# A change to a kernel

A Trainium2 kernel in raw Bass. Each change is traced through the code before it is run; then its result is given, and at the end why.

## The inputs

From the reference program:

~~~python
kernel_name = 'mk_xattn_ffn_d4_seqx_r8_367e93'
~~~

The reference program's inputs, by name, type and shape:

~~~text
x: float32 [4, 512, 128]
ctx_1024: float32 [4, 77, 128]
mask_BxS2_bf1: bool [4, 77]
mask_Bx1xSxS2_fk1: float32 [4, 1, 512, 77]
mask_BxS2_bk0: bool [4, 77]
L0_xattn_Wq: float32 [128, 128]
L0_xattn_bq: float32 [128]
L0_xattn_Wk: float32 [128, 128]
L0_xattn_bk: float32 [128]
L0_xattn_Wv: float32 [128, 128]
L0_xattn_bv: float32 [128]
L0_xattn_Wo: float32 [128, 128]
L0_xattn_bo: float32 [128]
L0_ffn_Wg: float32 [128, 8]
L0_ffn_gamma: float32 [8, 128]
L0_ffn_beta: float32 [8, 128]
L0_ffn_W1: float32 [8, 128, 512]
L0_ffn_b1: float32 [8, 512]
L0_ffn_W2: float32 [8, 512, 128]
L0_ffn_b2: float32 [8, 128]
L1_xattn_ln_x_g: float32 [128]
L1_xattn_ln_x_b: float32 [128]
L1_xattn_ln_l_g: float32 [128]
L1_xattn_ln_l_b: float32 [128]
L1_xattn_qn_g: float32 [64]
L1_xattn_kn_g: float32 [64]
L1_xattn_Wq: float32 [128, 1024]
L1_xattn_Wkv: float32 [128, 2048]
L1_xattn_Wout: float32 [1024, 128]
L1_xattn_bout: float32 [128]
L1_ffn_router_w: float32 [8, 128]
L1_ffn_actor_w1: float32 [50, 128]
L1_ffn_actor_b1: float32 [50]
L1_ffn_actor_w2: float32 [6, 50]
L1_ffn_actor_b2: float32 [6]
L1_ffn_gate_w: float32 [8, 336, 128]
L1_ffn_up_w: float32 [8, 336, 128]
L1_ffn_down_w: float32 [8, 128, 336]
L2_xattn_wq: float32 [128, 128]
L2_xattn_bq: float32 [128]
L2_xattn_wk: float32 [128, 128]
L2_xattn_bk: float32 [128]
L2_xattn_wv: float32 [128, 128]
L2_xattn_bv: float32 [128]
L2_xattn_wo: float32 [128, 128]
L2_xattn_bo: float32 [128]
L2_ffn_P_w: float32 [64, 128]
L2_ffn_U1: float32 [12, 64]
L2_ffn_U2: float32 [12, 64]
L2_ffn_U3: float32 [12, 64]
L2_ffn_W1: float32 [12, 512, 128]
L2_ffn_W2: float32 [12, 128, 512]
L2_ffn_b2: float32 [12, 128]
L3_xattn_ln_gamma: float32 [128]
L3_xattn_ln_beta: float32 [128]
L3_xattn_Wq: float32 [128, 512]
L3_xattn_Wkv: float32 [128, 1024]
L3_xattn_Wout: float32 [512, 128]
L3_ffn_router_w: float32 [128, 8]
L3_ffn_router_b: float32 [8]
L3_ffn_sw1: float32 [128, 256]
L3_ffn_sb1: float32 [256]
L3_ffn_sw2: float32 [256, 128]
L3_ffn_sb2: float32 [128]
L3_ffn_rw1: float32 [8, 128, 256]
L3_ffn_rb1: float32 [8, 256]
L3_ffn_rw2: float32 [8, 256, 128]
L3_ffn_rb2: float32 [8, 128]
~~~

## The kernel

This version passes the check below. Parts that the changes do not touch are left out, as marked.

~~~python
import math
from collections import namedtuple
from contextlib import ExitStack
import concourse.bass as bass
from concourse import mybir
F32 = mybir.dt.float32
F32R = mybir.dt.float32r
U8 = mybir.dt.uint8
U32 = mybir.dt.uint32
ALU = mybir.AluOpType
ACT = mybir.ActivationFunctionType
AX = mybir.AxisListType
P = 128
BATCH, SEQ, KEYS = 4, 512, 77
TILES = BATCH * SEQ // P
TPB = SEQ // P
HALVES = 2
NORM_EPS = 1e-5
# ... lines 19 to 23 left out
ROWS = ["L0_bv", "L0_bo", "L1_bout", "L2_bv", "L2_bo", "L3f_rb", "L1f_b2"]
class Core:
    def __init__(self, nc, ctx, dram, layers):
        self.nc, self.ctx, self.dram, self.layers = nc, ctx, dram, layers
        self.ps = ctx.enter_context(nc.psum_tensor("banks", [P, 8, 512], F32))
        self.spread = {tag: nc.dram_tensor(f"spread_{tag}", (P, P), F32).ap() for tag in ("L0f", "L1f", "L3f")}
        self.resid = self.sb(ctx, "resid", [P, TILES, P])
        self.normT = self.sb(ctx, "normT", [P, TILES * P])
# ... lines 32 to 37 left out
        self.ident = self.sb(ctx, "ident", [P, P])
        self.vecs = self.sb(ctx, "vecs", [P, NVEC])
        self.rows = self.sb(ctx, "rows", [P, len(ROWS), P])
# ... lines 41 to 44 left out
        self.count12 = self.sb(ctx, "count12", [P, 12])
    def sb(self, ctx, name, shape, dt=F32):
        return ctx.enter_context(self.nc.sbuf_tensor(f"sb_{name}", shape, dt))
    def sem(self, name):
        return self.nc.alloc_semaphore(name)
# ... lines 50 to 55 left out
        at = VECS[name][0] + i
# ... lines 57 to 65 left out
    for _ in range(n):
        pe.matmul(c.ps[:, bank, 0:P], c.ident[:], c.ident[:], start=True, stop=True)
class InOrder:
    def __init__(self, eng, sem):
        self.eng, self.sem, self.n = eng, sem, 0
    def __call__(self, ins, base=0):
        self.n += 1
        ins.then_inc(self.sem, 1)
        self.eng.wait_ge(self.sem, base + self.n)
def bcast(ap, dims):
    for i, d in enumerate(dims):
        if d is not None:
# ... lines 78 to 84 stand in the diff
    early = c.ctx.enter_context(ExitStack())
    made = LatentContext(c, early)
    with nc.Block() as block:
        @block.sync
        def _(sp):
            sp.dma_start(c.resid[:], d["x"]).then_inc(x_in, 16)
            sp.dma_start(c.ctxT[:], d["ctxT"]).then_inc(loaded, 16)
            fetch.sync(sp)
            sp.dma_start(c.rows[:], d["rows"]).then_inc(loaded, 16)
            sp.wait_ge(loaded, 32)
        @block.gpsimd
        def _(pool):
# ... lines 97 to 103 left out
            pool.affine_select(out=c.ident[:], in_=c.ident[:], compare_op=ALU.not_equal, fill=1.0, base=0,
                               pattern=[[-1, P]], channel_multiplier=1)
            step(pool.affine_select(out=c.head16[:], in_=c.head16[:], compare_op=ALU.is_ge, fill=0.0, base=0,
                                    pattern=[[-8, 16]], channel_multiplier=1))
            step(pool.affine_select(out=c.head16[:], in_=c.head16[:], compare_op=ALU.is_ge, fill=0.0, base=7,
                                    pattern=[[8, 16]], channel_multiplier=-1))
            step(pool.memset(c.pairsum[0:64, 0:64], 1.0))
# ... lines 111 to 116 stand in the diff
            made.tensor(pe)
            norm.turn(pe, 0, 1)
            norm.turn(pe, 1, 2)
        @block.scalar
        def _(act):
            made.sync(act)
            act.dma_start(c.vecs[:], d["vecs"]).then_inc(vecs_in, 16)
            made.scalar(act, vecs_in)
            norm.roots(act, 0, 3)
            norm.take(act, 0, 1)
            norm.take(act, 1, 2)
# ... lines 128 to 137 left out
class Fetch:
    def __init__(self, c, tag, turn, tiles):
        self.tile, self.sem, self.loads, at = {}, {}, [], 0
        for name, shape, loads in tiles:
# ... lines 142 to 152 left out
    def sync(self, sp):
        for tile, loaded, source in self.loads:
            sp.dma_start(tile, source).then_inc(self.sem[loaded], 16)
# ... lines 156 to 163 stand in the diff
            "stats", "mean", "work", "square", "root", "inverse", "std2"))
        self.stage, self.normT, self.high, self.low = c.norm_stage, c.normT, c.norm_high, c.norm_low
        self.order, self.steps = c.sem(f"{tag}_norm_order"), 0
        self.var_ready, self.std_ready, self.staged, self.turned, self.ready, self.parted = (c.sem(f"{tag}_norm_{n}") for n in (
            "var_ready", "std_ready", "staged", "turned", "ready", "parted"))
        self.kinds = 1 if inner_eps is None else 2
    def step(self, dve, ins):
        self.steps += 1
        ins.then_inc(self.order, 1)
        dve.wait_ge(self.order, self.steps)
    def moments(self, dve, first, last):
        c, at = self.c, slice(first * TPB, last * TPB)
        for n in range(first * TPB, last * TPB):
            ins = dve.bn_stats(self.stats[:, n, :], c.resid[:, n, :])
        self.step(dve, ins)
        me, mo = self.stats[:, at, 1], self.stats[:, at, 4]
        half, gap, spread = (self.work[:, i, at] for i in range(3))
# ... lines 181 to 185 left out
        self.step(dve, dve.scalar_tensor_tensor(out=gap, in0=gap, scalar=0.25, in1=gap, op0=ALU.mult, op1=ALU.mult))
        self.step(dve, dve.tensor_tensor(spread, spread, gap, ALU.add))
        ins = dve.tensor_scalar(self.square[:, 0, at], spread, NORM_EPS, None, ALU.add)
        if self.inner_eps is not None:
            ins = dve.tensor_scalar(self.square[:, 1, at], spread, 1.0 + self.inner_eps, NORM_EPS * self.inner_eps, ALU.mult, ALU.add)
        ins.then_inc(self.var_ready, last - first)
    def roots(self, act, first, last):
        at = slice(first * TPB, last * TPB)
        act.wait_ge(self.var_ready, last)
        act.activation(self.root[:, 0:self.kinds, at], self.square[:, 0:self.kinds, at], ACT.Sqrt).then_inc(self.std_ready, last - first)
    def scales(self, dve, first, last):
        at = slice(first * TPB, last * TPB)
        dve.wait_ge(self.std_ready, last)
        self.step(dve, dve.reciprocal(self.inverse[:, 0:self.kinds, at], self.root[:, 0:self.kinds, at]))
# ... lines 200 to 216 stand in the diff
        out = self.normT[:, b * SEQ:(b + 1) * SEQ]
        if self.gain is None:
            ins = act.activation(out, self.c.ps[:, bank, :], ACT.Copy)
        else:
            ins = act.activation(out, self.c.ps[:, bank, :], ACT.Identity, bias=self.shift, scale=self.gain)
        ins.then_inc(self.ready, 1)
    def part(self, dve, b):
        self.wait(dve, b)
        at = slice(b * SEQ, (b + 1) * SEQ)
        self.step(dve, dve.tensor_copy(self.high[:, at], self.normT[:, at]))
        dve.tensor_tensor(self.low[:, at], self.normT[:, at], self.high[:, at], ALU.subtract).then_inc(self.parted, 1)
    def wait(self, eng, b=BATCH - 1):
        eng.wait_ge(self.ready, b + 1)
    def wait_parts(self, eng, b=BATCH - 1):
        eng.wait_ge(self.parted, b + 1)
# ... lines 232 to 238 stand in the diff
    GROUP = 4
    COLS = P // GROUP if FB == 1 else D
    GROUPS = H // GROUP
    PROBS = TPB
# ... lines 243 to 246 left out
    with ExitStack() as ctx:
# ... lines 248 to 265 left out
        prob, top = c.sb(ctx, f"{tag}_prob", [P, PROBS, H * KEYS]), c.sb(ctx, f"{tag}_top", [P, HALVES, H])
# ... lines 267 to 272 left out
        keep_in, order, prepared, bias_added = (c.sem(f"{tag}_{n}") for n in ("keep_in", "order", "prepared", "bias_added"))
        k_done, kT_ready, kdiag_ready, v_done, v_clear, v_ready = (c.sem(f"{tag}_{n}") for n in (
            "k_done", "kT_ready", "kdiag_ready", "v_done", "v_clear", "v_ready"))
        q_done, q_ready, scored, masked, shifted, exped = (c.sem(f"{tag}_{n}") for n in (
            "q_done", "q_ready", "scored", "masked", "shifted", "exped"))
# ... lines 278 to 282 left out
        if split:
            K_AT, V_AT, TURN = (0,), Y, 4
            BANKS = 4
# ... lines 286 to 294 left out
        with nc.Block() as block:
            @block.sync
            def _(sp):
# ... lines 298 to 303 stand in the diff
                    pool.memset(v_all[:], 0.0).then_inc(v_clear, 1)
                def low_keys(b):
                    member = c.head16[:].rearrange("p (a g) -> p g a", g=GROUP)
                    if b == 0:
                        pool.wait_ge(k_low_ready, 1)
                    pool.tensor_tensor(kdiag_low[:, b, 0].rearrange("p (g a) k -> p g a k", g=GROUP),
                                       bcast(kT_low[:, 0, b * KEYS:(b + 1) * KEYS], [GROUP, H // GROUP, None]),
                                       bcast(member, [None, None, KEYS]), ALU.mult).then_inc(kdiag_low_ready, 1)
                def low_queries(b):
                    pool.wait_ge(q_high_ready, b + 1)
                    pool.tensor_tensor(q_low[:, b % HALVES], qT[:, b % HALVES, 0, :], q_high[:, b % HALVES], ALU.subtract).then_inc(q_low_ready, 1)
                def add_bias(b):
                    at = slice(b * TPB, (b + HALVES) * TPB)
                    pool.tensor_tensor(c.resid[:, at], c.resid[:, at], bcast(c.row(f"{tag}_bo"), [HALVES * TPB, None]), ALU.add).then_inc(bias_added, 1)
# ... lines 318 to 322 left out
                def divide(n):
                    for x in range(2):
                        pool.wait_ge(summed, n * 2 + x + 1)
                        half = slice(x * HALF, (x + 1) * HALF)
                        grid = prob[:, n % PROBS, :].rearrange("p (h k) -> p h k", h=H)[:, half]
                        pool.tensor_tensor(grid, grid, bcast(rsum[:, n % PROBS, half], [None, KEYS]), ALU.mult).then_inc(normed, 1)
# ... lines 329 to 634 left out
    def __init__(self, c, ctx, tag, width, k, tiles=TILES):
        self.c, self.width, self.k, self.tiles = c, width, k, tiles
        self.top = c.sb(ctx, f"{tag}_top", [P, tiles, 8])
        self.place = c.sb(ctx, f"{tag}_place", [P, tiles, 8], U32)
        self.placef = c.sb(ctx, f"{tag}_placef", [P, tiles, 8])
        self.hit = c.sb(ctx, f"{tag}_hit", [P, tiles, width, k])
# ... lines 641 to 658 left out
    def mark(self, dve, step):
        step(dve.tensor_tensor(self.hit[:], bcast(self.c.count12[:, 0:self.width], [self.tiles, None, self.k]),
                               bcast(self.placef[:, :, 0:self.k], [None, self.width, None]), ALU.is_equal))
    def weigh(self, dve, step, weights):
        step(dve.tensor_tensor(self.hit[:], self.hit[:], bcast(weights, [None, self.width, None]), ALU.mult))
# ... lines 664 to 666 left out
    def __init__(self, c, ctx, tag, n, tiles=TILES):
        self.c, self.n = c, n
        self.lead = c.sb(ctx, f"{tag}_lead", [P, tiles])
        self.exps = c.sb(ctx, f"{tag}_exps", [P, tiles, n])
        self.shifted, self.exped = c.sem(f"{tag}_rows_shifted"), c.sem(f"{tag}_rows_exped")
    def vector(self, dve, step, rows, lead=None):
# ... lines 673 to 677 left out
    def shift(self, dve, rows, lead):
        dve.tensor_tensor(self.exps[:], rows, bcast(lead, [None, self.n]), ALU.subtract).then_inc(self.shifted, 1)
    def divide(self, dve, step):
        dve.wait_ge(self.exped, 1)
        step(dve.tensor_reduce(self.lead[:], self.exps[:], AX.X, ALU.add))
        step(dve.reciprocal(self.lead[:], self.lead[:]))
        step(dve.tensor_tensor(self.exps[:], self.exps[:], bcast(self.lead[:], [None, self.n]), ALU.mult))
    def scalar(self, act):
        act.wait_ge(self.shifted, 1)
        act.activation(self.exps[:], self.exps[:], ACT.Exp).then_inc(self.exped, 1)
class TopTwo:
    E, FIRST = 8, 0
    CHOOSE_AT, FINISH_AT = 0, 0
    def __init__(self, c, ctx, norm, fetch):
        self.c, self.norm, self.fetch = c, norm, fetch
        self.wg = fetch.tile["wg"]
        self.rows = c.sb(ctx, "L0f_rows", [P, TILES, self.E])
        self.weight = c.sb(ctx, "L0f_weight", [P, TILES, self.E])
        self.total = c.sb(ctx, "L0f_total", [P, TILES])
        self.own = c.sb(ctx, "L0f_own", [P, P])
        self.top = TopK(c, ctx, "L0f", self.E, 2)
        self.soft = Softmax(c, ctx, "L0f", 2)
        self.scored, self.order = c.sem("L0f_scored"), c.sem("L0f_route_order")
# ... lines 701 to 705 left out
    def scalar(self, act):
        self.soft.scalar(act)
    def rank(self, dve):
        c, norm = self.c, self.norm
        self.step = step = InOrder(dve, self.order)
# ... lines 711 to 715 left out
        step = self.step
        self.soft.vector(dve, step, self.top.top[:, :, 0:2], self.top.top[:, :, 0])
        self.top.spread(dve, step, self.soft.exps[:], self.weight[:])
    def finish(self, dve):
        norm, step = self.norm, self.step
        step(dve.tensor_reduce(self.total[:], self.weight[:], AX.X, ALU.add))
        step(dve.tensor_tensor(self.total[:], self.total[:], norm.inverse[:, 0, :], ALU.mult))
    def add_own(self, dve, n):
        c, norm = self.c, self.norm
# ... lines 725 to 727 left out
    E, FIRST = 8, 0
# ... lines 729 to 732 left out
        self.c, self.fetch = c, fetch
        self.wr, self.a1, self.a2 = (fetch.tile[n] for n in ("wr", "a1", "a2"))
        self.hid = c.sb(ctx, "L1f_hid", [self.HID, TILES * P])
        self.rows = c.sb(ctx, "L1f_rows", [P, TILES, self.E])
# ... lines 737 to 739 left out
        self.top = TopK(c, ctx, "L1f", self.E, self.E)
        self.pick = TopK(c, ctx, "L1f_pick", 8, 1)
        self.soft = Softmax(c, ctx, "L1f", self.E)
        self.scored, self.order = c.sem("L1f_scored"), c.sem("L1f_route_order")
        self.hid_done, self.hid_ready = c.sem("L1f_actor_done"), c.sem("L1f_actor_ready")
# ... lines 745 to 760 left out
    def scalar(self, act):
        self.soft.scalar(act)
        for b in range(BATCH):
            act.wait_ge(self.hid_done, b + 1)
            act.activation(self.hid[:, b * SEQ:(b + 1) * SEQ], self.c.ps[0:self.HID, self.BANKS[b], :], ACT.Gelu_apprx_tanh,
                           bias=self.c.vec("L1f_b1")[0:self.HID]).then_inc(self.hid_ready, 1)
    def rank(self, dve):
        c = self.c
        self.step = step = InOrder(dve, self.order)
# ... lines 770 to 775 left out
        c, step = self.c, self.step
# ... lines 777 to 782 left out
    def finish(self, dve):
        c, step = self.c, self.step
        step(dve.tensor_tensor(self.keep[:], bcast(c.count12[:, 0:self.E], [TILES, None]),
                               bcast(self.pick.placef[:, :, 0], [None, self.E]), ALU.is_le))
        step(dve.tensor_tensor(self.keep[:], self.keep[:], self.top.top[:], ALU.mult))
        self.top.spread(dve, step, self.keep[:], self.weight[:])
class TopProbs:
    E, FIRST = 9, 1
    CHOOSE_AT, FINISH_AT = 0, 0
    def __init__(self, c, ctx, norm, fetch):
        self.c, self.fetch = c, fetch
        self.wr = fetch.tile["wr"]
        self.rows = c.sb(ctx, "L3f_rows", [P, TILES, 8])
        self.weight = c.sb(ctx, "L3f_weight", [P, TILES, 8])
        self.top = TopK(c, ctx, "L3f", 8, 2)
        self.soft = Softmax(c, ctx, "L3f", 8)
        self.scored, self.order = c.sem("L3f_scored"), c.sem("L3f_route_order")
# ... lines 800 to 804 left out
    def scalar(self, act):
        self.soft.scalar(act)
    def rank(self, dve):
        c = self.c
        self.step = step = InOrder(dve, self.order)
# ... lines 810 to 817 left out
    def finish(self, dve):
        self.top.spread(dve, self.step, self.top.top[:, :, 0:2], self.weight[:])
def dense_experts(c, norm, fetch, nxt, tag, router_kind, kind, R, F, lag):
    nc, ps = c.nc, c.ps
# ... lines 822 to 824 left out
    W1, W2 = MM * F * R, F * P
    GAIN, SHIFT = W1 + F, W1 + F + 1
    func = {"relu": ACT.Relu, "gelu": ACT.Gelu, "swiglu": ACT.Silu}[kind]
    SLOTS, HBANKS, YBANKS, SIDE = lag + 1, 4 // MM, (4, 5, 6), 7
    FIRST_PART = 2 * SEQ
    with ExitStack() as ctx:
        route = router_kind(c, ctx, norm, fetch)
        E, FIRST, TURN_AT = route.E, route.FIRST, route.FINISH_AT + 1
        STEPS = E * BATCH
        w1, w2 = (fetch.tile[n] for n in ("w1", "w2"))
        b2 = None if gated else fetch.tile["b2"]
# ... lines 836 to 843 left out
        share, total = c.sb(ctx, f"{tag}_share", [P, HALVES, SEQ]), c.sb(ctx, f"{tag}_summed", [P, BATCH, SEQ])
        w_in, wide_in = [fetch.sem["first"], fetch.sem["second"]], c.pair(f"{tag}_wide_in")
        w1_parted, w2_parted, part_order, shift_done, shift_ready = (c.sem(f"{tag}_{n}") for n in (
            "w1_parted", "w2_parted", "part_order", "shift_done", "shift_ready"))
        hid_done, gate_ready, hid_read, high_ready, hid_ready, out_done, out_read, combined = (c.sem(f"{tag}_{n}") for n in (
            "hid_done", "gate_ready", "hid_read", "high_ready", "hid_ready", "out_done", "out_read", "combined"))
        routed, weight_turned, weight_ready, stored, wide_begun, back, added, weighed = (c.sem(f"{tag}_{n}") for n in (
            "routed", "weight_turned", "weight_ready", "stored", "wide_begun", "back", "added", "weighed"))
# ... lines 852 to 855 left out
        with nc.Block() as block:
# ... lines 857 to 1064 left out
            def _(dve):
# ... lines 1066 to 1124 left out
                def finish(b):
                    dve.wait_ge(back, b + 1)
                    x = c.resid[:, b * TPB:(b + 1) * TPB, :]
                    dve.tensor_tensor(x, ps[:, b, :].rearrange("p (t d) -> p t d", t=TPB), x, ALU.add).then_inc(added, 1)
# ... lines 1129 to 1141 left out
                for s in range(STEPS):
# ... lines 1143 to 1155 left out
                    if s == route.FINISH_AT:
                        route.finish(dve)
                        dve.engine_nop().then_inc(routed, 1)
# ... lines 1159 to 1162 left out
                    if s == STEPS - 2 and nxt is not None:
                        dve.wait_ge(added, 2)
                        nxt.norm.moments(dve, 0, 2)
                        nxt.norm.scales(dve, 0, 2)
# ... lines 1167 to 1172 stand in the diff
        self.c = c
        sb = lambda name, shape, dt=F32: c.sb(ctx, f"L1_{name}", shape, dt)
# ... lines 1175 to 1177 left out
        self.ones, self.all_one, self.top_wide = sb("ones", [P, P], F32R), sb("all_one", [P, 64]), sb("top_wide", [P, P])
        self.cx, self.stage = sb("cx", [KEYS, BATCH, P]), sb("cstage", [KEYS, BATCH, P])
        self.keep, self.keepT = sb("keep", [P, BATCH, KEYS], U8), sb("keepT", [KEYS, BATCH], U8)
        self.stats, self.work = sb("cstats", [KEYS, BATCH, 6]), sb("cwork", [KEYS, 6, BATCH])
        sem = lambda name: c.sem(f"L1_{name}")
        self.ctx_in, self.keep_in, self.order, self.prepared = sem("ctx_in"), sem("keep_in"), sem("corder"), sem("prepared")
        self.var_ready, self.std_ready, self.staged, self.turned, self.ready = (sem(n) for n in ("cvar_ready", "cstd_ready", "cstaged", "cturned", "ctx_ready"))
    def sync(self, sp):
        sp.dma_start(self.cx[:], self.c.dram["ctx"]).then_inc(self.ctx_in, 16)
        sp.dma_start(self.keep[:], self.c.dram["keep_L1"]).then_inc(self.keep_in, 16)
        sp.dma_start(self.keepT[:], self.c.dram["keep_L1T"]).then_inc(self.keep_in, 16)
    def gpsimd(self, pool):
        pool.memset(self.ones[:].bitcast(F32), 1.0)
        pool.memset(self.all_one[:], 1.0)
        pool.memset(self.top_wide[:], 0.0)
# ... lines 1193 to 1197 left out
    def scalar(self, act, vecs_in):
        act.wait_ge(self.var_ready, 1)
        act.activation(self.work[:, 4, :], self.work[:, 3, :], ACT.Sqrt).then_inc(self.std_ready, 1)
        act.wait_ge(vecs_in, 16)
        act.wait_ge(self.turned, 1)
        act.activation(self.cT[:], self.c.ps[:, 0, 0:BATCH * KEYS], ACT.Identity, bias=self.c.vec("L1_xb"), scale=self.c.vec("L1_xg")).then_inc(self.ready, 1)
    def vector(self, dve, vecs_in):
        step = InOrder(dve, self.order)
# ... lines 1206 to 1209 left out
        half, gap, spread, var, std, mean = (self.work[:, i, :] for i in range(6))
# ... lines 1211 to 1236 left out
def latent_attention(c, norm, fetch, nxt, made):
    nc, ps = c.nc, c.ps
    PAIRS, D, CTX = 8, 64, KEYS + 1
    CHUNKS = TPB + 1
# ... lines 1241 to 1245 left out
    for turn in range(TURNS + 1):
# ... lines 1247 to 1253 left out
    with ExitStack() as ctx:
# ... lines 1255 to 1268 left out
        probT, total = c.sb(ctx, "L1_probT", [P, CHUNKS, 2, SEQ]), c.sb(ctx, "L1_total", [P, 2, 2, SEQ])
        rsum, mixedT = fetch.tile["rsum"], c.sb(ctx, "L1_mixedT", [P, SEQ])
        w_in, out_in, w_parted, padded = (c.sem(f"L1_{n}") for n in ("w_in", "out_in", "w_parted", "padded"))
# ... lines 1272 to 1284 left out
        O, SIDE, ELSEWHERE = ps[:, 6, :], 7, {MT: None, KC: 4, NKC: 4, VC: 4, V4: 5, Y: 6, KL: 6}
# ... lines 1286 to 1308 left out
            def _(sp):
                weights = c.dram["L1_w"].rearrange("j p w f -> p j w f")
                sp.dma_start(w_more[:], weights[:, 1:, 0:2]).then_inc(w_in, 16)
                sp.dma_start(wo[:], c.dram["L1_wo"].rearrange("j p d -> p j d")).then_inc(out_in, 16)
                nxt.fetch.sync(sp)
# ... lines 1314 to 1363 left out
                def halves(out, ones_of, moving):
                    for h in range(2):
                        last = pe.matmul(out[HEAD[h]], ones_of(h), moving(h), start=True, stop=True)
                    return last
# ... lines 1368 to 1844 left out
def mixture_addressed(c, norm, fetch, nxt):
# ... lines 1846 to 1851 left out
    with ExitStack() as ctx:
# ... lines 1853 to 1878 left out
        SIDE = 6
# ... lines 1880 to 2132 left out
def program(nc, dram, out, layers=(0, 8)):
    with ExitStack() as ctx:
# ... lines 2135 to 2137 left out
        halves = lambda name, source: [(u, ("first", "second")[u], source(d[name][u])) for u in range(HALVES)]
        flat = lambda w: w.rearrange("r f d -> r (f d)")
        plain = lambda tag, blocks: [(f"w{n}", [P, blocks * P], [(None, "w", d[f"{tag}_w{n}"])]) for n in "kvq"] + [
# ... lines 2141 to 2148 stand in the diff
                     ("wr", [P, 8], [(None, "small", d["L1f_wr"])]), ("a1", [P, 50], [(None, "small", d["L1f_a1"])]), ("a2", [50, 6], [(None, "small", d["L1f_a2"])])]),
            ("L2", plain("L2", 1) + [("masks", [P, TILES, KEYS], [(None, "mask", d["L2_mask"])])]),
            ("L2f", [("pw", [P, 64], [(None, "small", d["L2f_pw"])]), ("u", [64, 36], [(None, "small", d["L2f_u"])]), ("b2", [12, P], [(None, "small", d["L2f_b2"])]),
                     ("w1", [P, HALVES, 4 * P], halves("L2f_w1", lambda w: w))]),
            ("L3", plain("L3", 4)),
# ... lines 2154 to 2162 stand in the diff
            Norm(c, "L2f", 5, split=True),
# ... lines 2164 to 2173 stand in the diff
            lambda *stage: mixture_addressed(c, *stage),
            lambda *stage: cross_attention(c, *stage, "L3", 8, 64, 64 ** -0.5, "barred"),
            lambda *stage: dense_experts(c, *stage, "L3f", TopProbs, "gelu", P, 2, 2),
# ... lines 2177 to 2186 left out
            def _(sp):
                sp.dma_start(out, c.resid[:]).then_inc(stored, 16)
                sp.wait_ge(stored, 16)
def laid_out(i):
# ... lines 2191 to 2202 left out
    rows = np.zeros((len(ROWS), P), np.float32)
    for n, k in enumerate(["L0_xattn_bv", "L0_xattn_bo", "L1_xattn_bout", "L2_xattn_bv", "L2_xattn_bo", "L3_ffn_router_b", "L1_ffn_actor_b2"]):
        rows[n, :a[k].size] = a[k]
    E = 8
    packed = lambda w, b, *more: np.concatenate([w, b.reshape(len(b), -1, P).transpose(0, 2, 1), *(m[:, :, None] for m in more)], 2)
    both = lambda n: np.concatenate([a[f"L3_ffn_s{n}"][None], a[f"L3_ffn_r{n}"]])
    ctx = a["ctx_1024"]
    got = {
# ... lines 2211 to 2215 left out
        **{f"L0_w{n}": a[f"L0_xattn_W{n}"].T for n in "qkv"}, "L0_wo": a["L0_xattn_Wo"].T[:, None],
        **{f"L2_w{n}": a[f"L2_xattn_w{n}"].T for n in "qkv"}, "L2_wo": a["L2_xattn_wo"].T[:, None],
# ... lines 2218 to 2225 stand in the diff
        "L1f_gu": np.stack([a["L1_ffn_gate_w"].transpose(0, 2, 1), a["L1_ffn_up_w"].transpose(0, 2, 1)], 2),
        "L1f_dn": a["L1_ffn_down_w"].transpose(0, 2, 1).reshape(E, 3, 112, P).transpose(0, 2, 1, 3),
# ... lines 2228 to 2236 left out
def kernel(**inputs):
# ... lines 2238 to 2241 left out
    dram = {k: nc.dram_tensor(k, v.shape, mybir.dt.from_np(v.dtype), kind="ExternalInput").ap() for k, v in arrays.items()}
# ... lines 2243 to 2246 left out
~~~

## The check

Each version is built for the chip and then run in the instruction-level simulator with its race detector on. The run must end, and the outputs must be finite and agree with the reference within bounds. A version can fail by a data race, a semaphore race, a deadlock, NaN or inf, wrong values, a read of memory that it has not written, or a refusal by the build. The simulator fills memory that was never written with NaN and refuses most reads of bytes that still belong to an earlier tile.

## Change 1, to the kernel above

~~~diff
--- before.py
+++ after.py
@@ -78,7 +78,7 @@
             ap = ap.unsqueeze(i + 1)
     shape = [ap.shape[0]] + [s if d is None else d for d, s in zip(dims, ap.shape[1:])]
     return ap.broadcast_to(shape)
-def constants(c, norm, fetch):
+def constants(c, norm, fetch, slots):
     nc, d = c.nc, c.dram
     loaded, x_in, built, vecs_in, ident_ready = c.sem("loaded"), c.sem("x_in"), c.sem("built"), c.sem("vecs_in"), c.sem("ident_ready")
     counts = c.ctx.enter_context(nc.sbuf_tensor("counts", [P, 12], mybir.dt.int32))
@@ -111,6 +111,7 @@
             step(pool.memset(c.pairsum[64:128, 64:128], 1.0))
             pool.engine_nop().then_inc(ident_ready, 1)
             made.gpsimd(pool)
+            slots.gpsimd(pool)
         @block.tensor
         def _(pe):
             pe.wait_ge(ident_ready, 1)
@@ -156,8 +157,8 @@
     def wait(self, eng, loaded):
         eng.wait_ge(self.sem[loaded], 16 * sum(load[1] == loaded for load in self.loads))
 class Norm:
-    def __init__(self, c, tag, turn, early=3, inner_eps=None, gain=None, shift=None, split=False):
-        self.early = early
+    def __init__(self, c, tag, turn, early=3, inner_eps=None, gain=None, shift=None, split=False, rows=None):
+        self.early, self.rows = early, rows
         self.c, self.split, self.inner_eps, self.gain, self.shift = c, split, inner_eps, gain, shift
         small = c.norm_small[turn % 2]
         self.stats, self.mean, self.work, self.square, self.root, self.inverse, self.std2 = (small[n] for n in (
@@ -200,17 +201,19 @@
         if self.inner_eps is not None:
             self.step(dve, dve.tensor_tensor(self.std2[:, at], self.root[:, 1, at], self.inverse[:, 0, at], ALU.mult))
     def normalise(self, dve, b):
-        if b >= HALVES:
+        if b >= HALVES and self.rows is None:
             dve.wait_ge(self.turned, b - HALVES + 1)
         for t in range(TPB):
             n = b * TPB + t
-            ins = dve.tensor_scalar(self.stage[:, b % HALVES, t, :], self.c.resid[:, n, :], self.mean[:, n:n + 1],
+            ins = dve.tensor_scalar(self.staged_tile(b, t), self.c.resid[:, n, :], self.mean[:, n:n + 1],
                                     self.inverse[:, self.kinds - 1, n:n + 1], ALU.subtract, ALU.mult)
         ins.then_inc(self.staged, 1)
+    def staged_tile(self, b, t):
+        return self.stage[:, b % HALVES, t, :] if self.rows is None else self.rows.staged(b)[:, t, :]
     def turn(self, pe, b, bank):
         pe.wait_ge(self.staged, b + 1)
         for t in range(TPB):
-            ins = pe.transpose(self.c.ps[:, bank, t * P:(t + 1) * P], self.stage[:, b % HALVES, t, :], self.c.ident[:])
+            ins = pe.transpose(self.c.ps[:, bank, t * P:(t + 1) * P], self.staged_tile(b, t), self.c.ident[:])
         ins.then_inc(self.turned, 1)
     def take(self, act, b, bank):
         act.wait_ge(self.turned, b + 1)
@@ -232,7 +235,7 @@
     def parts(self, a, e):
         return self.high[:, a:e], self.low[:, a:e]
 Following = namedtuple("Following", "norm fetch")
-def cross_attention(c, norm, fetch, nxt, tag, H, D, score_scale, mask):
+def cross_attention(c, norm, fetch, nxt, tag, H, D, score_scale, mask, slots=None):
     nc, ps = c.nc, c.ps
     FB = H * D // P
     HB = H // FB
@@ -298,6 +301,8 @@
                 if mask == "barred":
                     sp.dma_start(keep[:], c.dram[f"{tag}_mask"]).then_inc(keep_in, 16)
                 nxt.fetch.sync(sp)
+                if slots is not None:
+                    slots.sync(sp)
             @block.gpsimd
             def _(pool):
                 if biased:
@@ -1167,6 +1172,302 @@
                         nxt.norm.normalise(dve, 0)
                         nxt.norm.normalise(dve, 1)
                 finish(BATCH - 1)
+                dve.wait_ge(added, BATCH)
+SLOT = P
+BLOCKS = (2 * BATCH * SEQ + 8 * (SLOT - 1)) // SLOT
+WIDE = P + 2
+SPARE, TOKENS = BLOCKS * SLOT, BATCH * SEQ
+class Slots:
+    def __init__(self, c, ctx, fetch):
+        nc = c.nc
+        self.rows = fetch.tile["rows"]
+        self.zero = c.sb(ctx, "L0f_zero", [P, WIDE])
+        self.blocks = nc.dram_tensor("L0f_blocks", (BLOCKS * SLOT, WIDE), F32).ap()
+        self.results = nc.dram_tensor("L0f_results", (SPARE + 2 * TOKENS, P), F32).ap()
+        self.cleared = c.sem("L0f_cleared")
+    def staged(self, b):
+        return self.rows[:, b * TPB:(b + 1) * TPB, 0:P]
+    def gpsimd(self, pool):
+        pool.memset(self.zero[:], 0.0)
+    def sync(self, sp):
+        sp.dma_start(self.blocks.rearrange("(n p) w -> p n w", p=P), bcast(self.zero[:], [BLOCKS, None])).then_inc(self.cleared, 16)
+def sparse_experts(c, norm, fetch, nxt, slots):
+    nc, ps = c.nc, c.ps
+    E, F, BUFS, WBUFS, TALL = 8, 4, 4, 3, BATCH * SEQ // SLOT
+    W1, W2 = F * P + 6, F * P
+    BIAS, GAIN, SHIFT = F * P, F * P + F, F * P + F + 1
+    FACTS = F + 2
+    SCORES, RANKS, SHIFTS = 7, 6, 5
+    XBANKS, HBANKS, YBANKS, BACKS = (0, 1), (2, 3), (4, 5), (6, 7)
+    with ExitStack() as ctx:
+        I32 = mybir.dt.int32
+        sb = lambda name, shape, dt=F32: c.sb(ctx, f"L0f_{name}", shape, dt)
+        sem = lambda name: c.sem(f"L0f_{name}")
+        wg, b2 = (fetch.tile[n] for n in ("wg", "b2"))
+        w1, both = sb("w1", [P, E, W1]), sb("both", [P, WBUFS, W1 + W2])
+        rows, total, own = sb("scores", [P, TILES, E]), sb("total", [P, TILES]), sb("own", [P, P])
+        top, soft = TopK(c, ctx, "L0f", E, 2), Softmax(c, ctx, "L0f", 2)
+        before, ones = sb("before", [P, P]), sb("ones", [P, P])
+        counts = sb("counts", [P, 3, E + TILES, E])
+        counted = counts[:, 2, E:]
+        numbers, number = sb("numbers", [P, 2 * BLOCKS + TILES], I32), sb("number", [P, 2 * BLOCKS + TILES])
+        block_no, spare, token_no = number[:, 0:BLOCKS], number[:, BLOCKS:2 * BLOCKS], number[:, 2 * BLOCKS:]
+        lower, limit = sb("lower", [P, E, E]), sb("limit", [P, TALL])
+        filled, shifted = sb("filled", [P, E, TALL]), sb("shifted", [P, E, E])
+        blocks_of, begin, end = sb("blocks_of", [P, E]), sb("begin", [P, E]), sb("end", [P, E])
+        spot, chosen, slot = sb("spot", [P, TILES, E]), sb("chosen", [P, TILES, 2, E]), sb("slot", [P, TILES, 2])
+        slot_no = sb("slot_no", [P, TILES, 2], I32)
+        expert, expert_no, mine = sb("expert", [P, BLOCKS]), sb("expert_no", [P, BLOCKS], I32), sb("mine", [P, BLOCKS, E])
+        facts, facts_all, fact = sb("facts", [P, FACTS, E]), sb("facts_all", [P, BLOCKS, FACTS, E]), sb("fact", [P, BLOCKS, FACTS])
+        later_rows = sb("later_rows", [P, TILES, WIDE])
+        got = sb("got", [P, BUFS, WIDE])
+        share, dest = sb("share", [P, BLOCKS]), sb("dest", [P, BLOCKS], I32)
+        x, hid, y, out = sb("x", [P, 2, SLOT]), sb("hid", [P, 2, F, SLOT]), sb("y", [P, 2, SLOT]), sb("out", [P, BUFS, P])
+        returned = sb("returned", [P, 2, TILES, P])
+        built, numbered, w_in, copied = sem("built"), sem("numbered"), sem("w_in"), sem("copied")
+        scored, order, shift_done, counts_ready, ranked, placed, tabled, dealt = (sem(n) for n in (
+            "scored", "route_order", "shift_done", "counts_ready", "ranked", "placed", "tabled", "dealt"))
+        both_in = [sem(f"both_in{i}") for i in range(WBUFS)]
+        got_in = [sem(f"got_in{i}") for i in range(BUFS)]
+        sent = [sem(f"sent{i}") for i in range(BUFS)]
+        x_turned, x_ready, hid_done, hid_ready, noted, out_done, y_ready, back, out_ready = (sem(n) for n in (
+            "x_turned", "x_ready", "hid_done", "hid_ready", "noted", "out_done", "y_ready", "back", "out_ready"))
+        back_in, added = [sem(f"back_in{b}") for b in range(BATCH)], sem("added")
+        with nc.Block() as block:
+            @block.sync
+            def _(sp):
+                def load_both(j):
+                    if j >= WBUFS:
+                        sp.wait_ge(out_done, j - WBUFS + 1)
+                    e = sp.value_load(expert_no[0:1, j:j + 1], min_val=0, max_val=E - 1)
+                    sp.dma_start(both[:, j % WBUFS], c.dram["L0f_both"][bass.ds(e, 1)].rearrange("e p w -> p (e w)")).then_inc(both_in[j % WBUFS], 16)
+                sp.dma_start(w1[:], c.dram["L0f_both"][:, :, 0:W1].rearrange("e p w -> p e w")).then_inc(w_in, 16)
+                nxt.fetch.sync(sp)
+                sp.wait_ge(tabled, 1)
+                for j in range(WBUFS):
+                    load_both(j)
+                sp.wait_ge(dealt, 16 * 2 * TILES)
+                for j in range(BLOCKS):
+                    if j >= BUFS:
+                        sp.wait_ge(x_turned, j - BUFS + 1)
+                        sp.wait_ge(noted, j - BUFS + 1)
+                    sp.dma_start(got[:, j % BUFS], slots.blocks[j * SLOT:(j + 1) * SLOT]).then_inc(got_in[j % BUFS], 16)
+                    if j >= BUFS and j - BUFS + WBUFS < BLOCKS:
+                        load_both(j - BUFS + WBUFS)
+                for j in range(BLOCKS - BUFS + WBUFS, BLOCKS):
+                    load_both(j)
+                for i in range(BUFS):
+                    sp.wait_ge(sent[i], 16 * len(range(i, BLOCKS, BUFS)))
+                for b in range(BATCH):
+                    for k in range(2):
+                        at = SPARE + k * TOKENS + b * SEQ
+                        sp.dma_start(returned[:, k, b * TPB:(b + 1) * TPB], slots.results[at:at + SEQ].rearrange("(t p) d -> p t d", p=P)).then_inc(back_in[b], 16)
+            @block.gpsimd
+            def _(pool):
+                pool.iota(numbers[:, 0:BLOCKS], pattern=[[1, BLOCKS]], base=0, channel_multiplier=0)
+                pool.iota(numbers[:, BLOCKS:2 * BLOCKS], pattern=[[P, BLOCKS]], base=0, channel_multiplier=1)
+                pool.iota(numbers[:, 2 * BLOCKS:], pattern=[[P, TILES]], base=SPARE, channel_multiplier=1).then_inc(built, 1)
+                pool.memset(ones[:], 1.0)
+                pool.memset(before[:], 1.0).then_inc(built, 1)
+                pool.wait_ge(built, 2)
+                pool.tensor_copy(number[:], numbers[:]).then_inc(numbered, 1)
+                pool.affine_select(out=before[:], in_=before[:], compare_op=ALU.is_ge, fill=0.0, base=-1,
+                                   pattern=[[1, P]], channel_multiplier=-1).then_inc(numbered, 1)
+                pool.wait_ge(slots.cleared, 16)
+                pool.wait_ge(copied, 1)
+                pool.wait_ge(placed, 1)
+                for n in range(TILES):
+                    for k in range(2):
+                        pool.indirect_dma_start(out=slots.blocks, out_offset=bass.IndirectOffsetOnAxis(ap=slot_no[:, n, k:k + 1], axis=0),
+                                                in_=(slots.rows, later_rows)[k][:, n, :], in_offset=None).then_inc(dealt, 16)
+                for j in range(BLOCKS):
+                    pool.wait_ge(out_ready, j + 1)
+                    pool.indirect_dma_start(out=slots.results, out_offset=bass.IndirectOffsetOnAxis(ap=dest[:, j:j + 1], axis=0),
+                                            in_=out[:, j % BUFS, :], in_offset=None).then_inc(sent[j % BUFS], 16)
+            @block.tensor
+            def _(pe):
+                norm.turn(pe, 2, 0)
+                norm.turn(pe, 3, 1)
+                norm.wait(pe)
+                fetch.wait(pe, "small")
+                for n in range(TILES):
+                    last = pe.matmul(ps[:, SCORES, n * E:(n + 1) * E], c.normT[:, n * P:(n + 1) * P], wg[:], start=True, stop=True)
+                last.then_inc(scored, 1)
+                pe.wait_ge(w_in, 16)
+                for e in range(E):
+                    for f in range(F):
+                        last = pe.matmul(ps[:, SHIFTS, f * E + e:f * E + e + 1], w1[:, e, f * P:(f + 1) * P], w1[:, e, SHIFT:SHIFT + 1], start=True, stop=True)
+                last.then_inc(shift_done, 1)
+                pe.wait_ge(numbered, 2)
+                pe.wait_ge(counts_ready, 1)
+                pe.matmul(ps[:, RANKS, 0:P], before[:], counted.rearrange("p n e -> p (n e)"), start=True, stop=False)
+                pe.matmul(ps[:, RANKS, 0:P], ones[:], counts[:, 1, E - 1:E - 1 + TILES].rearrange("p n e -> p (n e)"), start=False, stop=True)
+                pe.matmul(ps[:, RANKS, P:P + E], ones[:], counts[:, 1, E - 1 + TILES, :], start=True, stop=True).then_inc(ranked, 1)
+                def turn_rows(j):
+                    pe.wait_ge(got_in[j % BUFS], 16 * (j // BUFS + 1))
+                    if j >= 2:
+                        pe.wait_ge(x_ready, j - 1)
+                    pe.transpose(ps[:, XBANKS[j % 2], 0:SLOT], got[:, j % BUFS, 0:P], c.ident[:]).then_inc(x_turned, 1)
+                def hidden(j):
+                    pe.wait_ge(x_ready, j + 1)
+                    pe.wait_ge(both_in[j % WBUFS], 16 * (j // WBUFS + 1))
+                    if j >= 2:
+                        pe.wait_ge(hid_ready, (j - 1) * F)
+                    for f in range(F):
+                        pe.matmul(ps[:, HBANKS[j % 2], f * SLOT:(f + 1) * SLOT], both[:, j % WBUFS, f * P:(f + 1) * P], x[:, j % 2, :],
+                                  start=True, stop=True).then_inc(hid_done, 1)
+                def result(j):
+                    if j >= 2:
+                        pe.wait_ge(y_ready, j - 1)
+                    for f in range(F):
+                        pe.wait_ge(hid_ready, j * F + f + 1)
+                        last = pe.matmul(ps[:, YBANKS[j % 2], 0:SLOT], both[:, j % WBUFS, W1 + f * P:W1 + (f + 1) * P], hid[:, j % 2, f, :],
+                                         start=(f == 0), stop=(f == F - 1))
+                    last.then_inc(out_done, 1)
+                def turn_result(j):
+                    pe.wait_ge(y_ready, j + 1)
+                    if j >= 2:
+                        pe.wait_ge(out_ready, j - 1)
+                    pe.transpose(ps[:, BACKS[j % 2], 0:P], y[:, j % 2, :], c.ident[:]).then_inc(back, 1)
+                turn_rows(0)
+                turn_rows(1)
+                hidden(0)
+                for j in range(BLOCKS):
+                    if j + 2 < BLOCKS:
+                        turn_rows(j + 2)
+                    if j + 1 < BLOCKS:
+                        hidden(j + 1)
+                    result(j)
+                    if j > 0:
+                        turn_result(j - 1)
+                turn_result(BLOCKS - 1)
+                nxt.norm.turn(pe, 0, 0)
+                nxt.norm.turn(pe, 1, 1)
+            @block.scalar
+            def _(act):
+                act.preload_act_table_set("sqrt_and_others")
+                norm.roots(act, norm.early, BATCH)
+                norm.take(act, 2, 0)
+                norm.take(act, 3, 1)
+                act.activation(later_rows[:, :, 0:P], slots.rows[:, :, 0:P], ACT.Copy).then_inc(copied, 1)
+                soft.scalar(act)
+                def take_rows(j):
+                    act.wait_ge(x_turned, j + 1)
+                    if j >= 2:
+                        act.wait_ge(hid_done, (j - 1) * F)
+                    act.activation(x[:, j % 2, :], ps[:, XBANKS[j % 2], 0:SLOT], ACT.Copy, scale=fact[:, j, F + 1:F + 2]).then_inc(x_ready, 1)
+                def activate(j):
+                    if j >= 2:
+                        act.wait_ge(out_done, j - 1)
+                    act.wait_ge(hid_done, (j + 1) * F)
+                    for f in range(F):
+                        act.activation(hid[:, j % 2, f, :], ps[:, HBANKS[j % 2], f * SLOT:(f + 1) * SLOT], ACT.Relu, bias=fact[:, j, f:f + 1]).then_inc(hid_ready, 1)
+                act.wait_ge(tabled, 2)
+                take_rows(0)
+                take_rows(1)
+                activate(0)
+                for j in range(BLOCKS):
+                    if j + 2 < BLOCKS:
+                        take_rows(j + 2)
+                    if j + 1 < BLOCKS:
+                        activate(j + 1)
+                act.preload_act_table_set("sqrt_and_others")
+                nxt.norm.roots(act, 0, 2)
+                nxt.norm.take(act, 0, 0)
+                nxt.norm.take(act, 1, 1)
+            @block.vector
+            def _(dve):
+                step = InOrder(dve, order)
+                norm.moments(dve, norm.early, BATCH)
+                dve.memset(counts[:], 0.0)
+                dve.tensor_tensor(lower[:], bcast(c.count12[:, 0:E], [E, None]), bcast(c.count12[:, 0:E], [None, E]), ALU.is_lt)
+                norm.scales(dve, norm.early, BATCH)
+                norm.normalise(dve, 2)
+                norm.normalise(dve, 3)
+                dve.wait_ge(numbered, 1)
+                dve.tensor_scalar(limit[:], block_no[:, 0:TALL], float(SLOT), None, ALU.mult)
+                dve.tensor_copy(slots.rows[:, :, P + 1], token_no)
+                dve.tensor_scalar(later_rows[:, :, P + 1], token_no, float(TOKENS), None, ALU.add)
+                dve.wait_ge(scored, 1)
+                step(dve.tensor_tensor(rows[:], ps[:, SCORES, 0:TILES * E].rearrange("p (n e) -> p n e", n=TILES), bcast(norm.std2[:], [None, E]), ALU.mult))
+                top.find(dve, step, rows)
+                soft.shift(dve, top.top[:, :, 0:2], top.top[:, :, 0])
+                top.mark(dve, step)
+                step(dve.tensor_reduce(counted, top.hit[:], AX.X, ALU.add))
+                for gap, old, new in ((1, 2, 0), (2, 0, 1), (4, 1, 0), (8, 0, 1)):
+                    step(dve.tensor_tensor(counts[:, new, E:], counts[:, old, E:], counts[:, old, E - gap:E - gap + TILES], ALU.add))
+                dve.engine_nop().then_inc(counts_ready, 1)
+                soft.divide(dve, step)
+                dve.tensor_copy(slots.rows[:, :, P], soft.exps[:, :, 0])
+                dve.tensor_copy(later_rows[:, :, P], soft.exps[:, :, 1])
+                dve.wait_ge(ranked, 1)
+                step(dve.tensor_tensor(filled[:], bcast(ps[:, RANKS, P:P + E], [None, TALL]), bcast(limit[:], [E, None]), ALU.is_gt))
+                step(dve.tensor_reduce(blocks_of[:], filled[:], AX.X, ALU.add))
+                step(dve.tensor_tensor(shifted[:], lower[:], bcast(blocks_of[:], [E, None]), ALU.mult))
+                step(dve.tensor_reduce(begin[:], shifted[:], AX.X, ALU.add))
+                step(dve.scalar_tensor_tensor(out=spot[:], in0=bcast(begin[:], [TILES, None]), scalar=float(SLOT),
+                                              in1=ps[:, RANKS, 0:P].rearrange("p (n e) -> p n e", n=TILES), op0=ALU.mult, op1=ALU.add))
+                step(dve.tensor_tensor(chosen[:], top.hit[:].rearrange("p n e k -> p n k e"), bcast(spot[:], [None, 2, None]), ALU.mult))
+                step(dve.tensor_reduce(slot[:], chosen[:], AX.X, ALU.add))
+                dve.tensor_copy(slot_no[:], slot[:]).then_inc(placed, 1)
+                step(dve.tensor_tensor(end[:], begin[:], blocks_of[:], ALU.add))
+                step(dve.tensor_tensor(mine[:], bcast(end[:], [BLOCKS, None]), bcast(block_no, [None, E]), ALU.is_le))
+                step(dve.tensor_reduce(expert[:], mine[:], AX.X, ALU.add))
+                step(dve.tensor_scalar(expert[:], expert[:], float(E - 1), None, ALU.min))
+                dve.tensor_copy(expert_no[:], expert[:]).then_inc(tabled, 1)
+                dve.wait_ge(w_in, 16)
+                dve.wait_ge(shift_done, 1)
+                dve.tensor_tensor(facts[:, 0:F, :], ps[:, SHIFTS, 0:F * E].rearrange("p (f e) -> p f e", e=E),
+                                  w1[:, :, BIAS:BIAS + F].rearrange("p e f -> p f e"), ALU.add)
+                dve.tensor_copy(facts[:, F, :], b2[:])
+                dve.tensor_copy(facts[:, F + 1, :], w1[:, :, GAIN])
+                step(dve.tensor_tensor(mine[:], bcast(expert[:], [None, E]), bcast(c.count12[:, 0:E], [BLOCKS, None]), ALU.is_equal))
+                step(dve.tensor_tensor(facts_all[:], bcast(mine[:], [None, FACTS, None]), bcast(facts[:], [BLOCKS, None, None]), ALU.mult))
+                dve.tensor_reduce(fact[:], facts_all[:], AX.X, ALU.add).then_inc(tabled, 1)
+                step(dve.tensor_reduce(total[:], soft.exps[:], AX.X, ALU.add))
+                step(dve.tensor_tensor(total[:], total[:], norm.inverse[:, 0, :], ALU.mult))
+                for n in range(TILES):
+                    step(dve.tensor_scalar(own[:], c.resid[:, n, :], norm.mean[:, n:n + 1], total[:, n:n + 1], ALU.subtract, ALU.mult))
+                    step(dve.tensor_tensor(c.resid[:, n, :], c.resid[:, n, :], own[:], ALU.add))
+                def note(j):
+                    dve.wait_ge(got_in[j % BUFS], 16 * (j // BUFS + 1))
+                    dve.tensor_copy(share[:, j:j + 1], got[:, j % BUFS, P:P + 1])
+                    dve.tensor_tensor(dest[:, j:j + 1], got[:, j % BUFS, P + 1:P + 2], spare[:, j:j + 1], ALU.max).then_inc(noted, 1)
+                def add_bias(j):
+                    dve.wait_ge(out_done, j + 1)
+                    if j >= 2:
+                        dve.wait_ge(back, j - 1)
+                    dve.tensor_scalar(y[:, j % 2, :], ps[:, YBANKS[j % 2], 0:SLOT], fact[:, j, F:F + 1], None, ALU.add).then_inc(y_ready, 1)
+                def weigh(j):
+                    dve.wait_ge(back, j + 1)
+                    if j >= BUFS:
+                        dve.wait_ge(sent[j % BUFS], 16 * (j // BUFS))
+                    dve.tensor_scalar(out[:, j % BUFS], ps[:, BACKS[j % 2], 0:P], share[:, j:j + 1], None, ALU.mult).then_inc(out_ready, 1)
+                dve.wait_ge(tabled, 2)
+                note(0)
+                for j in range(BLOCKS):
+                    if j + 1 < BLOCKS:
+                        note(j + 1)
+                    add_bias(j)
+                    if j > 0:
+                        dve.wait_ge(noted, j)
+                        weigh(j - 1)
+                dve.wait_ge(noted, BLOCKS)
+                weigh(BLOCKS - 1)
+                def finish(b):
+                    dve.wait_ge(back_in[b], 32)
+                    at = slice(b * TPB, (b + 1) * TPB)
+                    step(dve.tensor_tensor(c.resid[:, at], c.resid[:, at], returned[:, 0, at], ALU.add))
+                    dve.tensor_tensor(c.resid[:, at], c.resid[:, at], returned[:, 1, at], ALU.add).then_inc(added, 1)
+                finish(0)
+                finish(1)
+                dve.wait_ge(added, 2)
+                nxt.norm.moments(dve, 0, 2)
+                nxt.norm.scales(dve, 0, 2)
+                nxt.norm.normalise(dve, 0)
+                nxt.norm.normalise(dve, 1)
+                finish(2)
+                finish(3)
                 dve.wait_ge(added, BATCH)
 class LatentContext:
     def __init__(self, c, ctx):
@@ -2141,8 +2442,7 @@
             ("wo", [P, blocks, P], [(None, "w", d[f"{tag}_wo"])])]
         fetches = [Fetch(c, tag, i, tiles) for i, (tag, tiles) in enumerate((
             ("L0", plain("L0", 1)),
-            ("L0f", [("w1", [P, HALVES, 4 * P + 6], halves("L0f_w1", lambda w: w)), ("w2", [P, HALVES, 4 * P], halves("L0f_w2", flat)),
-                     ("wg", [P, 8], [(None, "small", d["L0f_wg"])]), ("b2", [P, 8], [(None, "small", d["L0f_b2"])])]),
+            ("L0f", [("rows", [P, TILES, WIDE], []), ("wg", [P, 8], [(None, "small", d["L0f_wg"])]), ("b2", [P, 8], [(None, "small", d["L0f_b2"])])]),
             ("L1", [("first", [P, 2, P], [(None, "first", weights[:, 0, 0:2])]), ("values", [P, 8, P], [(None, "values", weights[:, :, 2])]),
                     ("rsum", [P, SEQ], [])]),
             ("L1f", [("w1", [P, HALVES, 2 * 336], halves("L1f_gu", lambda w: w.rearrange("d g f -> d (g f)"))), ("w2", [112, HALVES, 3 * P], halves("L1f_dn", flat)),
@@ -2154,9 +2454,10 @@
             ("L3f", [("w1", [P, HALVES, 2 * P + 2], halves("L3f_w1", lambda w: w)), ("w2", [P, HALVES, 2 * P], halves("L3f_w2", flat)),
                      ("wr", [P, 8], [(None, "small", d["L3f_wr"])]), ("b2", [P, 9], [(None, "small", d["L3f_b2"])])]),
         ))]
+        slots = Slots(c, ctx, fetches[1])
         norms = [
             Norm(c, "L0", 0),
-            Norm(c, "L0f", 1, inner_eps=1e-6, split=True),
+            Norm(c, "L0f", 1, inner_eps=1e-6, rows=slots),
             Norm(c, "L1", 2, early=2, inner_eps=1e-5, gain=c.vec("L1_lg"), shift=c.vec("L1_lb"), split=True),
             Norm(c, "L1f", 3, early=2, split=True),
             Norm(c, "L2", 4, early=2),
@@ -2164,10 +2465,10 @@
             Norm(c, "L3", 6, inner_eps=1e-5, gain=c.vec("L3_g"), shift=c.vec("L3_b")),
             Norm(c, "L3f", 7, split=True),
         ]
-        made, early = constants(c, norms[layers[0]], fetches[layers[0]])
+        made, early = constants(c, norms[layers[0]], fetches[layers[0]], slots)
         steps = [
-            lambda *stage: cross_attention(c, *stage, "L0", 16, 8, 8 ** -0.5, None),
-            lambda *stage: dense_experts(c, *stage, "L0f", TopTwo, "relu", P, 4, 2),
+            lambda *stage: cross_attention(c, *stage, "L0", 16, 8, 8 ** -0.5, None, slots),
+            lambda *stage: sparse_experts(c, *stage, slots),
             lambda *stage: latent_attention(c, *stage, made),
             lambda *stage: dense_experts(c, *stage, "L1f", Sampled, "swiglu", 112, 3, 2),
             lambda *stage: cross_attention(c, *stage, "L2", 16, 8, 8 ** -0.5, "scaled"),
@@ -2218,8 +2519,9 @@
         "L2_mask": a["mask_Bx1xSxS2_fk1"].reshape(TILES, P, KEYS).transpose(1, 0, 2),
         "keep_L1": np.broadcast_to(a["mask_BxS2_bf1"], (P, BATCH, KEYS)), "keep_L1T": a["mask_BxS2_bf1"].T,
         "L3_mask": np.broadcast_to(a["mask_BxS2_bk0"], (P, BATCH, KEYS)),
-        "L0f_wg": a["L0_ffn_Wg"], "L0f_w1": packed(a["L0_ffn_W1"], a["L0_ffn_b1"], a["L0_ffn_gamma"], a["L0_ffn_beta"]), "L0f_b2": a["L0_ffn_b2"].T,
-        "L0f_w2": a["L0_ffn_W2"].reshape(E, 4, P, P).transpose(0, 2, 1, 3),
+        "L0f_wg": a["L0_ffn_Wg"], "L0f_b2": a["L0_ffn_b2"].T,
+        "L0f_both": np.concatenate([packed(a["L0_ffn_W1"], a["L0_ffn_b1"], a["L0_ffn_gamma"], a["L0_ffn_beta"]),
+                                    a["L0_ffn_W2"].reshape(E, 4, P, P).transpose(0, 2, 1, 3).reshape(E, P, 4 * P)], 2),
         "L1_w": np.stack([a["L1_xattn_Wq"].reshape(P, 8, P), a["L1_xattn_Wkv"][:, :1024].reshape(P, 8, P), a["L1_xattn_Wkv"][:, 1024:].reshape(P, 8, P)], 2).transpose(1, 0, 2, 3),
         "L1_wo": a["L1_xattn_Wout"].reshape(8, P, P),
         "L1f_wr": a["L1_ffn_router_w"].T, "L1f_a1": a["L1_ffn_actor_w1"].T, "L1f_a2": a["L1_ffn_actor_w2"].T,
~~~

### Trace

1. The diff, hunk by hunk.
- `constants` takes `slots` and calls `slots.gpsimd(pool)`, a memset of `zero` [128, 130].
- `Norm` gains `rows`. For L0f the staged tile moves from `norm_stage` to `slots.rows[:, n, 0:128]`, and the `turned` wait is skipped.
- `cross_attention` for L0 issues `slots.sync(sp)`, a broadcast DMA of `zero` into DRAM `blocks` (semaphore `cleared`).
- New `Slots` and `sparse_experts`. `BLOCKS` = (4096 + 1016) // 128 = 39, `WIDE` = 130, `SPARE` = 4992. PSUM banks 0 to 7 are all used, with about 40 new semaphores, indirect scatters and a `value_load` DMA offset.
- The L0f fetch becomes `rows` (no load), `wg`, `b2`.
- The L0f norm loses `split` and gains `rows=slots`. The step list and host layout change to `L0f_both` [8, 128, 518 + 512].

2. `zero` and `blocks`. The memset sits in the `constants` block and the DMA in the L0 block, with no semaphore between them. Order rests on the block boundary, whose code is not printed; the passing kernel writes `c.rows` and `ident` in one block and reads them in later ones. The pool waits `cleared >= 16` before scattering. The index (n p) covers 39·128 = 4992 rows, so every row of `blocks` is written.

3. Staged rows. Batches 0 and 1 are normalised in the L0 block, whose lines are left out. Batches 2 and 3 are normalised here. Each batch has its own columns of `rows`, so the dropped `turned` wait guarded a reuse that no longer exists. Whether the fetch tile `rows` aliases another turn's buffer is decided by left-out lines 142 to 152. ACT's copy into `later_rows[:, :, 0:P]` follows `norm.take(act, 3, 1)`, which waits `turned >= 4`. That turn waited `staged >= 4`, so the rows are complete.

4. Pool preamble. Three iotas run, with only the last incrementing `built`. `pool.wait_ge(built, 2)` precedes the copy and the `affine_select`. `built` takes two increments and one wait at 2, the full count. `numbered` is incremented in queue order by the copy, then the select. DVE waits 1 and PE waits 2. `before` keeps element (p, i) where i − p − 1 ≥ 0, so out[i] sums partitions p < i, an exclusive rank within a tile.

5. Scatter sources. DVE writes columns 128 and 129 of `rows` and `later_rows` without increments, and `placed` comes many `step` waits later on the same engine. The pool waits `copied` and `placed`. Columns 0:128 (ACT) and 128:130 (DVE) of `later_rows` are disjoint. SP waits `dealt >= 512` for 32 scatters of 16, the full count, so one shared semaphore is sound.

6. Prefix sums. `counts` is [P, 3, 24, 8], memset to 0, with `step` waits before the first use. The gaps 1, 2, 4, 8 read `counts[:, old, 8-gap : 24-gap]`; for gap 8 that is 0:16, the padding rows 0 to 7 being zero. The planes go 2→0→1→0→1, giving an inclusive sum in plane 1. Rows 7:23 are the exclusive sum and row 23 is the total. In bank 6 the group on columns 0:128 is closed (`stop=True`) before `start=True` on 128:136. The Trainium skill page "PSUM — Partial Sum Buffer" states that `first_mm` clears bits and not data, so the ranks survive.

7. Placement. `lower[a, b]` is count[b] < count[a], so `begin[e]` sums the blocks of earlier experts. `limit` = 0, 128, …, 1920, and `blocks_of` = ceil(total/128) ≤ 16. The sum is at most 39, so every slot is below 4992 and unique. `expert[j]` counts the experts with end ≤ j, clamped to 7. `dest` = max(token row, j·128 + p): real rows carry ≥ 4992, padding rows carry 0 and take a spare ≤ 4991. All are unique, and rows 4992 to 9087 are each written once.

8. Same-engine hazards on DVE.
- `step(mine = is_equal)` rewrites `mine` after the reduce that read it was stepped.
- `facts` is written by three unstepped instructions, then one stepped instruction intervenes before the read.
- `limit` and `lower` are written ahead of several `step` waits that come before their readers.
- `share[:, j]` is read in `weigh(j)` after `wait_ge(noted, j + 1)`: at trip j+1 the wait is `noted >= j+1`, which covers `note(j)`.
- `fact` is read after `tabled >= 2`. Both `tabled` increments come from DVE in order.

9. Is there a cycle on the weight ring? SP loads the weights of blocks 0 to 2 first. At j = 4 it calls `load_both(3)`, waiting `out_done >= 1`. PE's order is turn_rows(0), (1), hidden(0), turn_rows(2), hidden(1), result(0), which needs only got 0 to 2 and both 0, 1. Trip 1: turn_rows(3), hidden(2), result(1). Trip 2: turn_rows(4) needs got 4, issued before `load_both(3)` and needing `x_turned >= 1`, `noted >= 1`; hidden(3) then has both 3. In general got j+2 is followed by `load_both(j+1)`, which waits `out_done >= j−1`, given by result(j−2). Before got j, SP needs `noted >= j−3`; DVE issues note(j−4) ahead of add_bias(j−5). The loop loads up to j−1 = 37 and the tail `range(38, 39)` loads 38. No cycle forms.

10. PSUM banks against other engines.
- Banks 0, 1: the takes finish before `norm.wait(pe)`. turn_rows(j) waits `x_ready >= j−1`.
- Banks 2, 3: ACT waits all four `hid_done` before reading. PE rewrites after `hid_ready >= (j−1)·4`.
- Bank 5: SHIFTS is read by DVE before `tabled` 2. result(1) follows `hid_ready`, which follows ACT's `tabled >= 2`.
- Banks 6, 7: RANKS and SCORES are read before `placed`. turn_result(0) waits `y_ready`, issued later on DVE.
- The final `nxt.norm.turn` into banks 0, 1 follows hidden(38), which waited `x_ready >= 39`.

11. Rings in SBUF. `x` is rewritten after `hid_done >= (j−1)·4`, `hid` after `out_done >= j−1`, `y` after `back >= j−1`. `out` slot j % 4 waits `sent >= 16·(j // 4)`; at j = 38 that is 144, nine earlier sends on slot 2. Each `got_in`, `both_in` and `sent` has one DMA in flight. SP's final waits are 160, 160, 160, 144. `back_in[b] >= 32` is the full count.

12. Operand legality. `take_rows` uses `ACT.Copy` with a pointer `scale` and no bias; the Trainium skill page "ScalarE: Activation LUTs" allows a per-partition scale, and whether the builder accepts it for Copy is not shown. No DVE instruction has two PSUM inputs, and GpSimd touches no PSUM. The int32 writes of `slot_no` and `dest` are exact below 2^24.

13. Space. The new tiles per partition include `w1` 16,576 B, `both` 12,360, `returned` 16,384, `later_rows` 8,320 and `facts_all` 7,488, about 75 KB in total, and they replace the dense stage's tiles. The resident total cannot be formed from the printed lines.

14. Values. The gain scales `x` per feature after the transpose, and the shift goes through W1ᵀβ plus b1. b2 is added before weighting. `own` adds (x − mean)·inverse₀·Σweights to `resid`, after the normalise reads, with steps between.

15. Weighing. No printed line yields a certain fault. The riskiest new access is the reload of `both[:, j % 3]`, closed by `sp.wait_ge(out_done, j - WBUFS + 1)`, since result(j−3) is its last reader. Residual risk lies in builder checks, SBUF space and the unstepped `facts` writes. The forecast is a pass.

Verdict before the run: it passes the check (chance of passing: 57 in 100).

### Result

The version passed the check.

## Why change 1 passed

A near version failed with a data race:

~~~text
RaceCondition: Single-core race (core 0)
WRITE(L0f_results) without proper synchronization with prior op WRITE(L0f_results) that updates L0f_sent3 to 80, but this WRITE only waited on L0f_sent3 >= 64 since its last clear or decrement (64 increments before that are not counted). Both are SDMA packets (numbered per (queue, engine) ring, over the whole run, in the order their producers registered them): prior is packets on SWDGE queue 0 (qPoolDynamic) engines 9,10,11,12,13,14,15 (#51 on engine 0); current is packets on SWDGE queue 0 (qPoolDynamic) engines 1,2,3,4,5,6,7,8,9,10,11,12,13,14,15 (#54 on engine 0): the two DMAs spray these by [cut]
[cut]
~~~

From that version to this one:

~~~diff
--- before.py
+++ after.py
@@ -1177,5 +1177,5 @@
 BLOCKS = (2 * BATCH * SEQ + 8 * (SLOT - 1)) // SLOT
 WIDE = P + 2
-DEST = BATCH * SEQ + 1
+SPARE, TOKENS = BLOCKS * SLOT, BATCH * SEQ
 class Slots:
     def __init__(self, c, ctx, fetch):
@@ -1184,5 +1184,5 @@
         self.zero = c.sb(ctx, "L0f_zero", [P, WIDE])
         self.blocks = nc.dram_tensor("L0f_blocks", (BLOCKS * SLOT, WIDE), F32).ap()
-        self.results = nc.dram_tensor("L0f_results", (2 * DEST, P), F32).ap()
+        self.results = nc.dram_tensor("L0f_results", (SPARE + 2 * TOKENS, P), F32).ap()
         self.cleared = c.sem("L0f_cleared")
     def staged(self, b):
@@ -1211,6 +1211,6 @@
         counts = sb("counts", [P, 3, E + TILES, E])
         counted = counts[:, 2, E:]
-        numbers, number = sb("numbers", [P, BLOCKS + TILES], I32), sb("number", [P, BLOCKS + TILES])
-        block_no, token_no = number[:, 0:BLOCKS], number[:, BLOCKS:]
+        numbers, number = sb("numbers", [P, 2 * BLOCKS + TILES], I32), sb("number", [P, 2 * BLOCKS + TILES])
+        block_no, spare, token_no = number[:, 0:BLOCKS], number[:, BLOCKS:2 * BLOCKS], number[:, 2 * BLOCKS:]
         lower, limit = sb("lower", [P, E, E]), sb("limit", [P, TALL])
         filled, shifted = sb("filled", [P, E, TALL]), sb("shifted", [P, E, E])
@@ -1261,10 +1261,11 @@
                 for b in range(BATCH):
                     for k in range(2):
-                        at = k * DEST + 1 + b * SEQ
+                        at = SPARE + k * TOKENS + b * SEQ
                         sp.dma_start(returned[:, k, b * TPB:(b + 1) * TPB], slots.results[at:at + SEQ].rearrange("(t p) d -> p t d", p=P)).then_inc(back_in[b], 16)
             @block.gpsimd
             def _(pool):
                 pool.iota(numbers[:, 0:BLOCKS], pattern=[[1, BLOCKS]], base=0, channel_multiplier=0)
-                pool.iota(numbers[:, BLOCKS:], pattern=[[P, TILES]], base=1, channel_multiplier=1).then_inc(built, 1)
+                pool.iota(numbers[:, BLOCKS:2 * BLOCKS], pattern=[[P, BLOCKS]], base=0, channel_multiplier=1)
+                pool.iota(numbers[:, 2 * BLOCKS:], pattern=[[P, TILES]], base=SPARE, channel_multiplier=1).then_inc(built, 1)
                 pool.memset(ones[:], 1.0)
                 pool.memset(before[:], 1.0).then_inc(built, 1)
@@ -1387,5 +1388,5 @@
                 dve.tensor_scalar(limit[:], block_no[:, 0:TALL], float(SLOT), None, ALU.mult)
                 dve.tensor_copy(slots.rows[:, :, P + 1], token_no)
-                dve.tensor_scalar(later_rows[:, :, P + 1], token_no, float(DEST), None, ALU.add)
+                dve.tensor_scalar(later_rows[:, :, P + 1], token_no, float(TOKENS), None, ALU.add)
                 dve.wait_ge(scored, 1)
                 step(dve.tensor_tensor(rows[:], ps[:, SCORES, 0:TILES * E].rearrange("p (n e) -> p n e", n=TILES), bcast(norm.std2[:], [None, E]), ALU.mult))
@@ -1432,5 +1433,5 @@
                     dve.wait_ge(got_in[j % BUFS], 16 * (j // BUFS + 1))
                     dve.tensor_copy(share[:, j:j + 1], got[:, j % BUFS, P:P + 1])
-                    dve.tensor_copy(dest[:, j:j + 1], got[:, j % BUFS, P + 1:P + 2]).then_inc(noted, 1)
+                    dve.tensor_tensor(dest[:, j:j + 1], got[:, j % BUFS, P + 1:P + 2], spare[:, j:j + 1], ALU.max).then_inc(noted, 1)
                 def add_bias(j):
                     dve.wait_ge(out_done, j + 1)
~~~

The most exposed new access is the result scatter, `pool.indirect_dma_start(out=slots.results, ...)` with offsets from `dest`. Before each scatter the pool waits only for `out_ready`, and `weigh` waits only for earlier sends of the same slot, `16 * (j // BUFS)`. Scatters from neighbouring slots are therefore in flight together and are safe only if their rows are disjoint.

Padding rows of `blocks` are zero, so their destination column reads 0. In the near version `note` copied that column straight into `dest`, so every padding row of every block went to row 0 of `results`. The message shows two writes of `L0f_results`, the earlier raising `sent3` to 80, the later ordered only after 64. The first is the fifth send of slot 3, block 19; the second is likely block 22 (not named; the packet numbers differ by 3).

The passing line is `dve.tensor_tensor(dest..., spare[:, j:j + 1], ALU.max)`. Padding takes its own row j·128 + p ≤ 4991, and real rows start at `SPARE` = 4992 and end at 9087. The rule comes from the Trainium skill page "DMA: Bandwidth & Descriptors": sharing an engine or queue does not order a DMA's write after an earlier DMA's write, a wait on the earlier one's completion semaphore does, and the page wants scatter indices unique within one DMA. Row 0 was likely never read back (`at` began at 1), so chip harm to outputs is not shown; not run.

The trace in hindsight. Step 7 decided it: padding rows take a spare row ≤ 4991 through the `max`, real rows carry ≥ 4992, so all destinations are unique. Step 13's total is low: the printed tiles of `sparse_experts` add up to about 85 KB per partition, not 75 KB. Nothing else rested on that figure. Step 15 ranked the `both` reload as the riskiest access; the near version's race points to the `results` scatter instead. The pass settles for the checker the doubts on `ACT.Copy` with a pointer scale (step 12), SBUF space (step 13) and the unstepped `facts` writes (step 8); it settles nothing about the chip. Step 2 rested on the unprinted block boundary, and step 3 on the left-out normalise of batches 0 and 1 and the `Fetch` allocation.

To carry over. When a change scatters padded blocks by indirect DMA with several sends in flight, work out the destination index of the padding rows as well as the real ones, and check that no row is named twice within a DMA or across DMAs that no semaphore wait orders.
